# A change to a kernel

A Trainium2 kernel in raw Bass. Each change is traced through the code before it is run; then its result is given, and at the end why.

## The kernel

This version passes the check below. Parts that the changes do not touch are left out, as marked.

~~~python
from contextlib import ExitStack
import concourse.bass as bass
from concourse import mybir
P = 128
CH = 4
SRC = CH
NB = 8
REL = 16
PARTS = 3
# ... lines 10 to 17 stand in the diff
BF16 = mybir.dt.bfloat16
I32 = mybir.dt.int32
U32 = mybir.dt.uint32
U8 = mybir.dt.uint8
AX_X = mybir.AxisListType.X
def need(eng, sem, count):
    if isinstance(count, int) and count <= 0:
        return
    eng.wait_ge(sem, count)
class Chain:
    def __init__(self, eng, sem):
        self.eng, self.sem, self.count = eng, sem, 0
    def mark(self, ins):
        ins.then_inc(self.sem, 1)
        self.count += 1
        return self.count
    def need(self, at):
        self.eng.wait_ge(self.sem, at)
    def link(self, ins):
        self.need(self.mark(ins))
def gnn_kernel(nc, x, src_cols, dst_cols, dst_next_cols, dst_rows, dst_prev_rows, type_line,
               weight_cols, pool_w, pool_b, ln_pool_g, ln_pool_b, final_w, final_b, ln_final_g, ln_final_b,
               coeff_raw, weight, comp, bias, out):
    N, D = x.shape
    TILES = src_cols.shape[1]
    EP = TILES * P
    ROWS = CH * P
    DENSE = -(-N // ROWS)
    TAIL = (N - (DENSE - 1) * ROWS) // CH
    EDGE = -(-TILES // CH)
# ... lines 48 to 59 stand in the diff
        def sem(name):
            return ctx.enter_context(nc.semaphore(name))
        ident = sb("ident", [P, P])
        part_id = sb("part_id", [P, 1])
        row_mean = sb("row_mean", [P, 16])
        w_cen = sb("w_cen", [P, 12, D])
        vec_raw = sb("vec_raw", [P, 7, D])
        vec_cen = sb("vec_cen", [P, 3, D])
        bias3 = sb("bias3", [PARTS, CH * D], BF16)
# ... lines 69 to 80 stand in the diff
        src_i = sb("src_i", [P, TILES], I32)
        dst_i = sb("dst_i", [P, TILES], I32)
        dst_n = sb("dst_n", [P, TILES], I32)
        scat_i = sb("scat_i", [P, TILES], I32)
        same_next = sb("same_next", [P, TILES])
        e_scale = sb("e_scale", [P, TILES])
# ... lines 87 to 93 stand in the diff
        carry_col = sb("carry_col", [TILES, 1])
        same_rows = sb("same_rows", [TILES, P], U8)
        rows = sb("rows", [P, SLOTS, CH + 1, D])
        x_dst = sb("x_dst", [P, SLOTS, D])
        xT = sb("xT", [P, 2, CH + 1, D])
        pooled = sb("pooled", [P, 2, D])
        work = sb("work", [P, 8 * CH, D])
        agg_now = sb("agg_now", [P, 2, CH, D])
        outb = sb("outb", [P, 2, CH, D])
# ... lines 103 to 108 left out
        y_root = sb("y_root", [P, EDGE * CH * D])
        w_raw = y_root[:, 0:12 * D].rearrange("p (w d) -> p w d", w=12)
        zero = pooled[:, 0, :]
        x1 = work[:, 0:2 * CH, :].rearrange("p (b c) d -> p b c d", b=2)
# ... lines 113 to 123 stand in the diff
        y_rows = agg_now[:, 1, :, :].rearrange("p (b t) d -> p b t d", b=2)
        ps = ctx.enter_context(nc.psum_tensor("ps", [P, 8, 512], F32))
        def banks(a, n):
            return ps[:, a:a + n, :].rearrange("p b n -> p (b n)")
# ... lines 128 to 158 stand in the diff
        def is_group(c, k):
            return 0 <= c - k < GROUPS
        def is_dense(c, k):
            return 0 <= c - k < DENSE
        def is_tile(c, k):
            return 0 <= c - k < TILES
        def since(c, first, every):
            assert (c - first) % every == 0
            return (c - first) // every
        block = ctx.enter_context(nc.Block())
        @block.sync
        def _(sp):
            def load(c):
                g, slot = c, c % SLOTS
# ... lines 173 to 181 left out
                sp.dma_start(into, of).then_inc(rows_in[slot], 16)
            sp.dma_start(w_raw[:, W_TOP, :], final_w[0:D, :]).then_inc(S["first_in"], 16)
            load(0)
            for tile, ap in ((d_cur, dst_rows), (d_prev, dst_prev_rows)):
                sp.dma_start(tile[:, :], ap).then_inc(S["rows_of_dst_in"], 16)
            sp.dma_start(w_raw[:, W_POOL, :], pool_w).then_inc(S["pool_in"], 16)
            def step(s):
# ... lines 189 to 192 left out
                if c == 0:
                    sp.wait_ge(S["mask_made"], 1)
                    sp.dma_start(mask_line.rearrange("o (t e) -> (o t) e", e=P), same_rows[:, :]).then_inc(S["mask_stored"], 16)
                    load(2)
                    sp.wait_ge(S["mask_stored"], 16)
                    sp.dma_start(same_prev[:, :], mask_line.broadcast_to([P, EP])).then_inc(S["masks_in"], 16)
                if c == 1:
                    for w, ap in ((W_BOT, final_w[D:2 * D, :]), (W_ROOT, weight[NB])):
                        sp.dma_start(w_raw[:, w, :], ap).then_inc(S["rest_in"], 16)
                    sp.dma_start(w_raw[:, W_BASE:W_BASE + NB, :], weight[0:NB].rearrange("b k n -> k b n")) \
                        .then_inc(S["bases_in"], 16)
                if is_tile(c, 0):
                    slot = c % SLOTS
                    sp.wait_ge(dst_in[slot], 16 * since(c + SLOTS, slot, SLOTS))
                    sp.dma_start(x_dst_table[:, bass.ds(s * D, D)], x_dst[:, slot, :]).then_inc(dst_stored[slot], 16)
                if c + 1 in (DENSE, DENSE + 2):
                    for j in range(SLOTS):
                        sp.wait_ge(dst_stored[j], 16 * (len(range(j, TILES, SLOTS)) - (c + 1 == DENSE)))
# ... lines 211 to 221 stand in the diff
                    b_ = x1[:, b, :, :].rearrange("p c d -> p (c d)")
                    tail = c - 4 == DENSE - 1
                    sp.dma_start(x1_tail if tail else x1_groups[s - 4], b_[0:TAIL] if tail else b_) \
                        .then_inc(x1_stored[b], 16)
                if is_dense(c, 7):
                    sp.wait_ge(S["dve_o"], s - 6)
                    b_ = outb[:, b, :, :].rearrange("p c d -> p (c d)")
# ... lines 229 to 236 stand in the diff
                pool.dma_start(tile[:, :], ap).then_inc(S["index_in"], 16)
            pool.memset(zero[:, :], 0.0).then_inc(S["const_ready"], 1)
            pool.memset(one[:, :], 1.0).then_inc(S["const_ready"], 1)
            pool.memset(ones3[:, :], 1.0).then_inc(S["const_ready"], 1)
            pool.memset(ones_sq[:, :], 1.0).then_inc(S["const_ready"], 1)
            pool.iota(part_id[:, :], [[0, 1]], base=0, channel_multiplier=1,
# ... lines 243 to 248 stand in the diff
            pool.wait_ge(S["index_in"], 16 * 2)
            last_node = pool.to_reg(N - 1)
            def indirect(*args):
                return pool.indirect_dma_start(*args, bounds_check=last_node, oob_is_err=False)
            def by(columns, t):
                return bass.IndirectOffsetOnAxis(ap=columns[:, t:t + 1].bitcast(U32), axis=0)
            def gather(rows_of, table, columns, t):
                return pool.indirect_dma_start(rows_of, None, table, by(columns, t))
            def gather_src(t):
                slot = t % SLOTS
                gather(rows[:, slot, SRC, :], x[:, :], src_i, t).then_inc(src_in[slot], 16)
            def gather_dst(t):
                slot = t % SLOTS
                indirect(x_dst[:, slot, :], None, x[:, :], by(dst_i, t)).then_inc(dst_in[slot], 16)
            def scale_src(t):
                slot = t % SLOTS
                pool.wait_ge(src_in[slot], 16 * (t // SLOTS + 1))
                r = rows[:, slot, SRC, :]
                pool.tensor_tensor(r, r, e_scale[:, t:t + 1].broadcast_to([P, D]), ALU.mult).then_inc(S["scaled"], 1)
# ... lines 268 to 273 left out
            def step(s):
# ... lines 275 to 277 left out
                if is_dense(s, 3):
                    pool.wait_ge(S["dve_t"], s - 2)
                    h = hn[:, (s - 3) % SLOTS, :, :]
                    pool.tensor_tensor(h, h, vec_raw[:, BET_F:BET_F + 1, :].broadcast_to([P, CH, D]),
                                       ALU.add).then_inc(S["pool_b"], 1)
                if is_tile(s, -3):
                    t = s + 3
                    if t >= SLOTS:
                        pool.wait_ge(dst_stored[t % SLOTS], 16 * since(t, t % SLOTS, SLOTS))
# ... lines 287 to 291 left out
                if is_group(s, 4) and not is_dense(s, 4):
                    d = s - 4 - DENSE
                    n = LAST_TILES if s - 4 == GROUPS - 1 else CH
                    if d == 0:
                        pool.wait_ge(S["scat_ready"], 1)
                        for j in range(2):
                            pool.wait_ge(x1_stored[j], 16 * (DENSE // 2))
# ... lines 299 to 305 left out
            n_even = len([g for g in range(EDGE) if (g + DENSE + 4) % 2 == 0])
            for b, n in ((0, n_even), (1, EDGE - n_even)):
                short = (GROUPS + 3) % 2 == b
                pool.wait_ge(x1_scattered[b], 16 * (n * CH - (CH - LAST_TILES) * short))
# ... lines 310 to 332 stand in the diff
        @block.tensor
        def _(pe):
            pe.wait_ge(S["ident_ready"], 1)
            pe.wait_ge(S["const_ready"], N_CONST)
            def step(s):
                c = s
                slot, b = c % SLOTS, c % 2
                if c == 5:
                    pe.wait_ge(S["root_ready"], 1)
                if is_group(c, 5):
# ... lines 343 to 345 left out
                    for m in range(CH):
                        last = pe.transpose(VT[:, cols(m, m + 1)], x1[:, 1 - b, m, :], ident[:, :])
                    last.then_inc(S["pe_c"], 1)
                if is_group(c, 6):
# ... lines 350 to 352 left out
                    elif c >= 8:
                        pe.wait_ge(S["act_o"], s - 7 - DENSE)
                    for m in range(CH):
                        last = pe.matmul(Y[b][:, cols(m, m + 1)], x1T[:, b, m, :], w_cen[:, W_ROOT, :],
                                         start=True, stop=True, skip_group_check=True)
                    last.then_inc(S["pe_d"], 1)
                if is_group(c, 0):
                    need(pe, S["act_a"], s)
                    pe.wait_ge(rows_in[slot], 16 * since(c + SLOTS, slot, SLOTS))
                    if is_tile(c, 0):
                        pe.wait_ge(*((S["first_scaled"], 1) if c == 0 else (S["scaled"], s)))
                    for m in range(CH + 1 if is_tile(c, 0) else CH):
                        last = pe.transpose(XT[:, cols(m, m + 1)], rows[:, slot, m, :], ident[:, :])
                    last.then_inc(S["pe_a"], 1)
                if c == 1:
                    pe.wait_ge(S["setup_dve"], 2)
                if is_group(c, 1):
# ... lines 370 to 372 left out
                    for m in range(CH):
                        last = pe.matmul(H[1 - b][:, cols(m, m + 1)], xT[:, 1 - b, m, :], w_cen[:, W_TOP, :],
                                         start=False, stop=is_dense(c, 1), skip_group_check=True)
                        if not is_dense(c, 1):
                            last = pe.matmul(H[1 - b][:, cols(m, m + 1)], agg_now[:, 1 - b, m, :],
                                             w_cen[:, W_BOT, :], start=False, stop=True, skip_group_check=True)
                    last.then_inc(S["pe_b"], 1)
                if is_tile(c, 2):
                    pe.wait_ge(S["dve_te"], s - 1)
                if is_tile(c, 4):
                    pe.wait_ge(S["dve_scan"], s - 3)
                if is_tile(c, 3):
# ... lines 385 to 387 left out
                    pe.matmul(PT, edge_beta3[:, :], ones3[:, :], start=True, stop=False, skip_group_check=True)
                    pe.matmul(PT, pooled[:, 1 - b, :], ident[:, :], start=False, stop=True, skip_group_check=True) \
                        .then_inc(S["pe_cp"], 1)
                if is_tile(c, 1):
# ... lines 392 to 397 stand in the diff
                pe.wait_ge(S["deg_dve"], 1)
                pe.matmul(GT[0:1, 0:TILES], seg[:, 1, P - 1:P], ident[0:TILES, 0:TILES], start=True, stop=True)
                pe.matmul(GT[0:1, P:P + TILES], seg[:, 2, P - 1:P], ident[0:TILES, 0:TILES], start=True, stop=True) \
# ... lines 401 to 405 left out
            def to_columns():
                pe.wait_ge(S["deg_dve"], 3)
                pe.transpose(GT[:, 0:TILES], seg[:, 4, :], ident[0:TILES, 0:TILES]).then_inc(S["deg_pe"], 1)
# ... lines 409 to 413 left out
            beside = {1: ends, 2: carries, 3: to_columns, 4: root_column_sums}
            for s in range(LAST_A + 1):
                step(s)
            pe.wait_ge(S["act_o"], EDGE)
# ... lines 418 to 464 stand in the diff
        @block.scalar
        def _(act):
            vectors = (final_b, bias, pool_b, ln_final_g, ln_final_b, ln_pool_g, ln_pool_b)
            def vector_in(v, landed):
                act.dma_start(vec_raw[:, v, :], vectors[v].broadcast_to([P, D])).then_inc(landed, 16)
            act.dma_start(soft[:, 0:1], coeff_raw.broadcast_to([P, 1])).then_inc(S["coeff_in"], 16)
# ... lines 471 to 477 left out
            act.wait_ge(S["soft_act"], 1)
            nc.scalar.activation(soft[:, 3:4], soft[:, 2:3], ACT.Ln, bias=1.0).then_inc(S["soft_act"], 1)
            nc.scalar.activation(soft[:, 6:7], soft[:, 2:3], ACT.Sqrt)
# ... lines 481 to 488 stand in the diff
                def squared(bank, kind):
                    for m in range(CH):
                        last = nc.scalar.activation(junk[:, kind * CH + m, :], bank[:, cols(m, m + 1)], ACT.Square,
# ... lines 492 to 502 left out
                    nc.scalar.activation(st[:, 7, :], st[:, 6, :], ACT.Sqrt).then_inc(S["act_q"], 1)
                if is_dense(c, 6):
                    act.wait_ge(S["pe_d"], s - 5)
# ... lines 506 to 511 stand in the diff
                    act.wait_ge(S["act_q"], s - 1)
                    act.wait_ge(S["dve_m"], s - 3)
                    need(act, S["pe_c"], s - 5)
                    if is_dense(c, 6):
                        act.wait_ge(x1_stored[b], 16 * since(c, 4 + b, 2))
                    elif is_group(c, 6):
                        act.wait_ge(x1_scattered[b], 16 * CH * since(c, DENSE + 4 + (b + DENSE + 4) % 2, 2))
                    for m in range(X1_ACT):
                        last = nc.scalar.activation(x1[:, b, m, :], hn[:, (c - 4) % SLOTS, m, :], ACT.Identity,
                                                    bias=st[:, 3, TOP + m:TOP + m + 1],
                                                    scale=st[:, 7, RES + m:RES + m + 1])
                    last.then_inc(S["act_x"], 1)
# ... lines 524 to 530 left out
                if is_group(c, 0):
# ... lines 532 to 535 left out
                    n = CH + 1 if is_tile(c, 0) else CH
                    if not is_dense(c, 0):
                        act.wait_ge(S["dve_scan"], min((c - DENSE + 1) * CH, TILES))
# ... lines 539 to 544 stand in the diff
                step(s)
            def step_c(s):
                c = s
                b = c % 2
# ... lines 549 to 565 stand in the diff
                step_c(s)
        @block.vector
        def _(dve):
# ... lines 569 to 573 left out
            def centre(to, of, mean):
                n = to.shape[1]
                own.link(dve.tensor_reduce(mean, of, AX_X, ALU.add))
                own.link(dve.tensor_scalar(mean, mean, 1.0 / D, None, ALU.mult))
                own.mark(dve.tensor_tensor(to, of, mean.unsqueeze(2).broadcast_to([P, n, D]), ALU.subtract))
# ... lines 579 to 600 stand in the diff
                own.link(dve.tensor_copy(high, whole))
                own.link(dve.scalar_tensor_tensor(less, high, part_mask[0:PARTS, 0, 1:2], whole, ALU.mult, ALU.add))
                own.link(dve.tensor_copy(mid, less))
                own.link(dve.scalar_tensor_tensor(last, mid, part_mask[0:PARTS, 0, 2:3], less, ALU.mult, ALU.add))
# ... lines 605 to 624 left out
            dve.tensor_tensor(same_rows[:, :], d_cur[:, :], d_prev[:, :], ALU.is_equal).then_inc(S["mask_made"], 1)
# ... lines 626 to 632 left out
            dve.tensor_tensor(w_cen[:, 1:2, :], w_raw[:, 1:2, :], row_mean[:, 1:2].unsqueeze(2).broadcast_to([P, 1, D]),
                              ALU.subtract).then_inc(S["setup_dve"], 1)
            same, pos, run, deg = (seg[:, k, :] for k in (0, 1, 2, 3))
            def runs_in_rows():
# ... lines 637 to 640 left out
                dve.tensor_tensor_scan(pos, deg, deg, 0.0, ALU.mult, ALU.add).then_inc(S["deg_dve"], 1)
            def bottom_and_root():
# ... lines 643 to 648 left out
                dve.tensor_tensor(w_cen[:, W_BOT:W_ROOT + 1, :], w_raw[:, W_BOT:W_ROOT + 1, :],
                                  row_mean[:, W_BOT:W_ROOT + 1].unsqueeze(2).broadcast_to([P, 2, D]),
                                  ALU.subtract).then_inc(S["root_centred"], 1)
            def root_with_bias():
# ... lines 653 to 660 left out
            def ends_and_beta():
                edge_beta()
                tile_ends()
# ... lines 664 to 670 stand in the diff
                own.link(dve.tensor_copy(carry[:, 1, 0:TILES], GT[0:1, P:P + TILES]))
                dve.tensor_tensor_scan(carry[:, 2, 1:TILES], carry[:, 1, 0:TILES - 1], carry[:, 0, 0:TILES - 1], 0.0,
                                       ALU.mult, ALU.add).then_inc(S["deg_dve"], 1)
            def inverse_degrees():
                dve.wait_ge(S["deg_pe"], 2)
                own.link(dve.tensor_copy(carry_col[:, :], GT[0:TILES, 0:1]))
                own.link(dve.scalar_tensor_tensor(pos, run, carry_col[:, 0:1], pos, ALU.mult, ALU.add))
                own.link(dve.tensor_scalar(deg, pos, 1.0, None, ALU.add))
                dve.reciprocal(seg[:, 4, :], deg).then_inc(S["deg_dve"], 1)
            def degree_columns():
# ... lines 681 to 715 stand in the diff
                own.mark(dve.scalar_tensor_tensor(st[:, 1, a:b], m2e, D * LN_EPS, m2o, ALU.add, ALU.add))
                return at
            def spread(a, b):
# ... lines 719 to 724 left out
            def step(s):
# ... lines 726 to 731 left out
                if stats:
                    own.need(own.count)
                    first = moments(RES, TOP)
                    own.mark(dve.tensor_tensor(st[:, 3, RES:TOP], bn[:, RES:TOP, 1], bn[:, RES:TOP, 4], ALU.add))
                    read_at = own.count
                if fresh:
# ... lines 738 to 740 left out
                    dve.scalar_tensor_tensor(h, h, 0.0, rows[:, (c - 3) % SLOTS, 0:CH, :].rearrange("p c d -> p (c d)"),
                                             ALU.max, ALU.add).then_inc(S["dve_v"], 1)
                if stats:
                    own.need(first)
                    at = spread(RES, TOP)
# ... lines 746 to 754 left out
                    at = variance(RES, TOP)
# ... lines 756 to 763 left out
                if is_tile(c, 4):
# ... lines 765 to 769 left out
                    dve.tensor_tensor_scan(agg_line[:, bass.ds((s - 4) * P, P)], same_prev[:, bass.ds((s - 4) * P, P)],
                                           PT, before, ALU.mult, ALU.max).then_inc(S["dve_scan"], 1)
                if stats:
                    dve.wait_ge(S["act_q"], s - 1)
                if is_group(c, 4):
                    need(dve, S["act_x"], s - 4)
                    dve.scalar_tensor_tensor(st[:, 3, TOP:TOP + CH], st[:, 3, RES:TOP], -0.5, st[:, 7, RES:TOP],
                                             ALU.mult, ALU.mult).then_inc(S["dve_m"], 1)
                if is_tile(c, 2):
                    need(dve, S["pe_cp"], s - 3)
                    dve.scalar_tensor_tensor(pooled[:, b, :], HE, st[:, 7, EDG:EDG + 1],
                                             vec_raw[:, GAM_P, :], ALU.mult, ALU.mult).then_inc(S["dve_te"], 1)
                if is_group(c, 2):
                    for m in range(CH):
                        last = dve.scalar_tensor_tensor(hn[:, (c - 2) % SLOTS, m, :], H[b][:, cols(m, m + 1)],
# ... lines 785 to 788 left out
                    last.then_inc(S["dve_t"], 1)
                stats_of(2)
                stats_of(3)
                if is_dense(c, 7):
                    if c >= 9:
                        dve.wait_ge(out_stored[b], 16 * since(c, 8 - b, 2))
# ... lines 795 to 802 left out
                if is_group(c, 4):
                    dve.wait_ge(S["dve_m"], s - 3)
                    need(dve, S["pe_c"], s - 5)
                    if is_dense(c, 6):
                        dve.wait_ge(x1_stored[b], 16 * since(c, 4 + b, 2))
                    elif is_group(c, 6):
                        dve.wait_ge(x1_scattered[b], 16 * CH * since(c, DENSE + 4 + (b + DENSE + 4) % 2, 2))
                    for m in range(X1_ACT, CH):
                        last = dve.scalar_tensor_tensor(x1[:, b, m, :], hn[:, (c - 4) % SLOTS, m, :],
                                                        st[:, 7, RES + m:RES + m + 1],
                                                        st[:, 3, TOP + m:TOP + m + 1].broadcast_to([P, D]),
                                                        ALU.mult, ALU.add)
# ... lines 815 to 824 stand in the diff
            def step_c(s):
                c = s
                b = c % 2
# ... lines 828 to 849 stand in the diff
                    dve.wait_ge(S["dve_y"], s - 3)
                    for n in range(PAIR):
                        at = own.mark(dve.bn_stats(bn[:, n, :], y_rows[:, b, n, :]))
                product(0)
                if last_pair:
                    own.need(at)
                    at = moments(0, PAIR)
                if 0 <= c - 3 < PAIRS:
                    dve.wait_ge(S["pe_m"], s - 2)
                    need(dve, S["pe_s"], s - 4)
                    need(dve, S["dve_sum"], s - 3)
                    first = 0.0 if c == 3 else sums[:, b, PAIR - 1, D - 1:D]
                    dve.tensor_tensor_scan(sums[:, 1 - b, :, :].rearrange("p t d -> p (t d)"),
                                           same_prev[:, bass.ds((s - 3) * PAIR * P, PAIR * P)],
                                           MT[1 - b][:, 0:PAIR * D], first, ALU.mult, ALU.add) \
                       .then_inc(S["dve_sum"], 1)
                if last_pair:
                    own.need(at)
                    at = spread(0, PAIR)
                product(1)
                if last_pair:
# ... lines 871 to 873 left out
                    dve.reciprocal(st[:, 6, 0:PAIR], st[:, 5, 0:PAIR]).then_inc(S["dve_r"], 1)
            for s in range(LAST_C + 1):
                step_c(s)
def kernel(x, src, dst, edge_type_16, edge_weight, L0_gnn_pool_w, L0_gnn_pool_b, L0_gnn_ln_pool_g,
# ... lines 878 to 883 left out
    N, E = x.shape[0], src.shape[0]
# ... lines 885 to 915 left out
~~~

## The check

Each version is built for the chip and then run in the instruction-level simulator with its race detector on. The run must end, and the outputs must be finite and agree with the reference within bounds. A version can fail by a data race, a semaphore race, a deadlock, NaN or inf, wrong values, a read of memory that it has not written, or a refusal by the build. The simulator fills memory that was never written with NaN and refuses most reads of bytes that still belong to an earlier tile.

## Change 1, to the kernel above

~~~diff
--- before.py
+++ after.py
@@ -10,8 +10,12 @@
 LN_EPS = 1e-5
 SKIP = 1 << 20
 SLOTS = 4
-TYPE_TILES = 2 * SLOTS
+TYPE_TILES = 8
+LINE_BLOCKS = 4
+GATHER_SLOTS = 8
+OUT_LAG = 6
 PAIR = 2
+COEF_SLOTS = 3
 ALU = mybir.AluOpType
 ACT = mybir.ActivationFunctionType
 F32 = mybir.dt.float32
@@ -48,12 +52,17 @@
     GROUPS = DENSE + EDGE
     LAST_TILES = TILES - (EDGE - 1) * CH
     PAIRS = TILES // PAIR
+    BLOCKS = -(-TILES // TYPE_TILES)
+    LINES = -(-BLOCKS // LINE_BLOCKS)
+    LINE_STEP = EDGE // 6
+    TYPE_STEP = GROUPS - 13
     assert DENSE == TILES and D == P and (N - (DENSE - 1) * ROWS) % CH == 0 and TILES % PAIR == 0
     LAST_A = GROUPS + 6
     LAST_C = PAIRS + 3
     x1_table = nc.dram_tensor("x1_table", [N, D], F32).ap()
     mask_line = nc.dram_tensor("mask_line", [1, TILES * P], U8).ap()
     x_dst_table = nc.dram_tensor("x_dst_table", [P, TILES * D], F32).ap()
+    coef_line = nc.dram_tensor("coef_line", [TILES, NB, P], F32).ap()
     with ExitStack() as ctx:
         def sb(name, shape, dt=F32):
             return ctx.enter_context(nc.sbuf_tensor(name, shape, dt))
@@ -69,12 +78,11 @@
         pool_bias3 = sb("pool_bias3", [PARTS, D], BF16)
         edge_beta3 = sb("edge_beta3", [PARTS, D], BF16)
         ones3 = sb("ones3", [PARTS, P], BF16)
-        comp_raw = sb("comp_raw", [PARTS * REL, NB])
-        comp_split = sb("comp_split", [PARTS * REL, PARTS, NB], BF16)
-        comp_rest = sb("comp_rest", [PARTS * REL, 2, NB])
-        comp_rep = sb("comp_rep", [PARTS * REL, NB, P], BF16)
+        comp_blocks = sb("comp_blocks", [P, TYPE_TILES * NB])
+        rel_row = sb("rel_row", [P, REL])
+        types_i = sb("types_i", [TILES, P], I32)
+        types_f = sb("types_f", [TILES, P])
         part_mask = sb("part_mask", [P, 2, PARTS])
-        rel_id = sb("rel_id", [PARTS * REL, 1])
         one = sb("one", [P, 1])
         ones_sq = sb("ones_sq", [P, P])
         soft = sb("soft", [P, 7])
@@ -87,7 +95,7 @@
         e_weight = sb("e_weight", [P, TILES])
         inv_deg = sb("inv_deg", [P, TILES])
         same_prev = sb("same_prev", [P, EP], U8)
-        onehot = sb("onehot", [PARTS * REL, EP], BF16)
+        coefs = sb("coefs", [P, COEF_SLOTS, PAIR, NB, P])
         d_cur = sb("d_cur", [TILES, P], I32)
         d_prev = sb("d_prev", [TILES, P], I32)
         carry = sb("carry", [1, 3, P])
@@ -113,11 +121,15 @@
         x1T = work[:, 2 * CH:4 * CH, :].rearrange("p (b c) d -> p b c d", b=2)
         hn = work[:, 4 * CH:8 * CH, :].rearrange("p (b c) d -> p b c d", b=4)
         agg_line = agg_all[:, :, :].rearrange("p t d -> p (t d)")
-        types = y_root[0:PARTS * REL, 24 * D:24 * D + TYPE_TILES * P].bitcast(I32)
+        onehot = y_root[:, (EDGE - 4) * CH * D:(EDGE - 4) * CH * D + TILES * REL]
+        onehot_t = x_dst[:, :, :].rearrange("p s d -> p (s d)")
+        line_rows = outb[0:TYPE_TILES * NB, :, :, :].rearrange("p b c d -> p b (c d)")
         def bias_rows(k, n):
             return y_root[0:PARTS, (12 + 2 * k) * D:(12 + 2 * k + n) * D].rearrange("p (v d) -> p v d", v=n)
         def bias_halves(k, n):
             return y_root[0:PARTS, (20 + k) * D:(20 + k) * D + n * D // 2].bitcast(BF16).rearrange("p (v d) -> p v d", v=n)
+        gathered = rows[:, :, :, :].rearrange("p s c d -> p (s c) d")
+        out_tiles = outb[:, :, :, :].rearrange("p b c d -> p (b c) d")
         seg = agg_now[0:TILES, :, :, :].rearrange("p b c d -> p (b c) d")
         prod = work[:, :, :].rearrange("p (b m t) d -> p b m t d", b=2, m=NB)
         sums = agg_now[:, 0, :, :].rearrange("p (b t) d -> p b t d", b=2)
@@ -128,31 +140,38 @@
         XT, H = banks(0, 2), [banks(2, 1), banks(3, 1)]
         VT, HE, PT = banks(4, 1), ps[:, 5, 0:D], ps[:, 5, D:2 * D]
         Y = [banks(6, 1), banks(7, 1)]
-        CB = [banks(0, 2), banks(2, 2)]
         HALF = NB // 2
-        GT, MT, ST = banks(4, 1), [banks(5, 1), banks(6, 1)], banks(7, 1)
+        GT, GX, MT, ST = banks(4, 1), [banks(4, 1), banks(5, 1)], [banks(2, 1), banks(3, 1)], [banks(6, 1), banks(7, 1)]
+        TY = banks(5, 1)
         names = ("first_in", "pool_in", "rest_in", "coeff_in", "e_weight_in", "vectors_in", "bases_in", "rows_of_dst_in", "index_in", "edges_in", "mask_made", "mask_stored",
-                 "masks_in", "types_in", "onehot", "comp_ready", "const_ready", "ident_ready", "scat_ready",
+                 "masks_in", "types_in", "comp_in", "types_cast", "types_t", "onehot_made", "onehot_pe", "onehot_copied", "line_pe", "line_made", "const_ready", "ident_ready", "scat_ready",
                  "setup_dve", "bases_dve", "soft_dve", "soft_act", "pe_a", "act_a", "pe_b", "pe_e", "act_h", "dve_q", "act_q", "dve_m",
                  "dve_t", "dve_te", "pool_b", "beta_ready", "act_e", "scaled", "first_scaled", "e_ready", "dve_v", "dve_x", "act_x", "dve_o", "pe_c", "pe_cp", "act_c", "dve_scan", "pe_d",
                  "act_y", "act_o", "dve_own", "deg_dve", "deg_pe", "root_centred", "col_sums", "root_ready", "c_own", "pe_g", "act_g",
-                 "pe_cb", "dve_prod", "pe_m", "dve_y", "dve_sum", "pe_s", "dve_r", "act_r", "act_out")
+                 "dve_prod", "pe_m", "dve_y", "dve_sum", "pe_s", "dve_r", "act_r", "act_out")
         S = {n: sem(n) for n in names}
         def sems(name, n):
             return [sem(f"{name}{j}") for j in range(n)]
         rows_in, dst_in, src_in = sems("rows_in", SLOTS), sems("dst_in", SLOTS), sems("src_in", SLOTS)
         dst_stored = sems("dst_stored", SLOTS)
         x1_stored, x1_scattered, out_stored = sems("x1_stored", 2), sems("x1_scattered", 2), sems("out_stored", 2)
-        x1_in, out_scattered = sems("x1_in", SLOTS), sems("out_scattered", SLOTS)
+        x1_in, out_scattered = sems("x1_in", GATHER_SLOTS), sems("out_scattered", SLOTS)
+        line_stored, coefs_in = sems("line_stored", LINES), sems("coefs_in", COEF_SLOTS)
         full = (DENSE - 1) * ROWS
         x_groups, x1_groups, out_groups = (
             t[0:full, :].rearrange("(g p c) d -> g p (c d)", p=P, c=CH) for t in (x, x1_table, out))
         x_tail, x1_tail, out_tail = (t[full:N, :].rearrange("(p c) d -> p (c d)", c=CH) for t in (x, x1_table, out))
         W_TOP, W_POOL, W_BOT, W_ROOT, W_BASE = 0, 1, 2, 3, 4
         GAM_F, BET_F, GAM_P, BET_P = 3, 4, 5, 6
-        N_CONST = 7
+        N_CONST = 9
         X1_ACT = CH - 1
-        TYPE_PARTS = -(-TILES // TYPE_TILES)
+        def line_of(c, k):
+            r, rest = divmod(c - TYPE_STEP - 2 - k, LINE_STEP)
+            return r if rest == 0 and 0 <= r < LINES else None
+        def blocks_of(r):
+            return range(r * LINE_BLOCKS, min((r + 1) * LINE_BLOCKS, BLOCKS))
+        def tiles_of(block):
+            return min(TYPE_TILES, TILES - block * TYPE_TILES)
         RES, TOP, ROOT, EDG = 0, CH, 2 * CH, 3 * CH
         def cols(a, b):
             return slice(a * D, b * D)
@@ -211,11 +230,13 @@
                 if is_group(c, -1) and c + 1 >= SLOTS:
                     sp.wait_ge(S["dve_v"], s - 2)
                     load(c + 1)
-                if c % TYPE_TILES == 0 and is_tile(c, 0):
-                    n = min(TYPE_TILES, TILES - c)
-                    need(sp, S["onehot"], s // SLOTS)
-                    sp.dma_start(types[:, 0:n * P], type_line[:, bass.ds(s * P, n * P)]
-                                 .broadcast_to([PARTS * REL, n * P])).then_inc(S["types_in"], 16)
+                if c == 3:
+                    sp.dma_start(types_i[:, :], type_line.rearrange("o (t e) -> (o t) e", e=P)) \
+                        .then_inc(S["types_in"], 16)
+                    sp.wait_ge(S["const_ready"], N_CONST)
+                    for k in range(TYPE_TILES):
+                        sp.dma_start(comp_blocks[k * REL:(k + 1) * REL, k * NB:(k + 1) * NB], comp) \
+                            .then_inc(S["comp_in"], 16)
                 if is_dense(c, 4):
                     sp.wait_ge(S["act_x"], s - 3)
                     sp.wait_ge(S["dve_x"], s - 3)
@@ -229,8 +250,22 @@
                     tail = c - 7 == DENSE - 1
                     sp.dma_start(out_tail if tail else out_groups[s - 7], b_[0:TAIL] if tail else b_) \
                         .then_inc(out_stored[b], 16)
+                r = line_of(c, 3)
+                if r is not None:
+                    sp.wait_ge(S["line_made"], r + 1)
+                    for j, k in enumerate(blocks_of(r)):
+                        n = tiles_of(k)
+                        sp.dma_start(coef_line[k * TYPE_TILES:k * TYPE_TILES + n].rearrange("t b e -> (t b) e"),
+                                     line_rows[0:n * NB, r % 2, j * P:(j + 1) * P]).then_inc(line_stored[r], 16)
             for s in range(LAST_A + 1):
                 step(s)
+            for q in range(PAIRS):
+                r = q * PAIR // (TYPE_TILES * LINE_BLOCKS)
+                sp.wait_ge(line_stored[r], 16 * len(blocks_of(r)))
+                need(sp, S["dve_prod"], 2 * (q - COEF_SLOTS + 1))
+                sp.dma_start(coefs[:, q % COEF_SLOTS, :, :, :].rearrange("p t b e -> p (t b e)"),
+                             coef_line[q * PAIR:(q + 1) * PAIR].rearrange("(o t) b e -> o (t b e)", o=1)
+                             .broadcast_to([P, PAIR * NB * P])).then_inc(coefs_in[q % COEF_SLOTS], 16)
         @block.gpsimd
         def _(pool):
             for tile, ap in ((src_i, src_cols), (dst_i, dst_cols)):
@@ -243,6 +278,9 @@
                       allow_small_or_imprecise_dtypes=True).then_inc(S["const_ready"], 1)
             pool.memset(agg_all[:, TILES:EDGE * CH, :], 0.0).then_inc(S["const_ready"], 1)
             pool.memset(carry[:, :, :], 0.0).then_inc(S["const_ready"], 1)
+            pool.memset(comp_blocks[:, :], 0.0).then_inc(S["const_ready"], 1)
+            pool.iota(rel_row[:, :], [[1, REL]], base=0, channel_multiplier=0,
+                      allow_small_or_imprecise_dtypes=True).then_inc(S["const_ready"], 1)
             pool.wait_ge(S["const_ready"], N_CONST)
             pool.affine_select(out=ident[:, :], in_=zero[:, :], compare_op=ALU.not_equal, fill=1.0, base=0,
                                pattern=[[-1, P]], channel_multiplier=1).then_inc(S["ident_ready"], 1)
@@ -310,23 +348,23 @@
             for j in range(2):
                 pool.wait_ge(out_stored[j], 16 * (DENSE // 2))
             def gather_x1(q):
-                slot = q % SLOTS
+                slot = q % GATHER_SLOTS
                 for n in range(PAIR):
-                    gather(rows[:, slot, n, :], x1_table[:, :], src_i, q * PAIR + n) \
+                    gather(gathered[:, slot * PAIR + n, :], x1_table[:, :], src_i, q * PAIR + n) \
                         .then_inc(x1_in[slot], 16)
-            for q in range(2):
+            for q in range(GATHER_SLOTS - 1):
                 gather_x1(q)
             def step_c(s):
-                if s + 2 < PAIRS:
-                    need(pool, S["pe_g"], s - 1)
-                    gather_x1(s + 2)
-                if 0 <= s - 4 < PAIRS:
-                    pool.wait_ge(S["act_out"], s - 3)
+                ahead, done = s + GATHER_SLOTS - 1, s - OUT_LAG
+                if ahead < PAIRS:
+                    need(pool, S["pe_g"], s)
+                    gather_x1(ahead)
+                if 0 <= done < PAIRS:
+                    pool.wait_ge(S["act_out"], done + 1)
                     for n in range(PAIR):
-                        indirect(out[:, :], by(scat_i, (s - 4) * PAIR + n),
-                                 outb[:, s % 2, PAIR * (s // 2 % 2) + n, :], None) \
-                            .then_inc(out_scattered[s % SLOTS], 16)
-            for s in range(LAST_C + 1):
+                        indirect(out[:, :], by(scat_i, done * PAIR + n), out_tiles[:, done % SLOTS * PAIR + n, :], None) \
+                            .then_inc(out_scattered[done % SLOTS], 16)
+            for s in range(PAIRS + OUT_LAG):
                 step_c(s)
             for j in range(SLOTS):
                 pool.wait_ge(out_scattered[j], 16 * PAIR * len(range(j, PAIRS, SLOTS)))
@@ -392,6 +430,27 @@
                     pe.matmul(HE, ones3[:, :], pool_bias3[:, :], start=True, stop=False, skip_group_check=True)
                     pe.matmul(HE, xT[:, 1 - b, SRC, :], w_cen[:, W_POOL, :],
                               start=False, stop=True, skip_group_check=True).then_inc(S["pe_e"], 1)
+                if c == TYPE_STEP:
+                    pe.wait_ge(S["types_cast"], 1)
+                    pe.wait_ge(S["dve_scan"], TILES)
+                    pe.transpose(TY[:, 0:TILES], types_f[:, :], ident[0:TILES, 0:TILES]).then_inc(S["types_t"], 1)
+                r = line_of(c, 0)
+                if r is not None:
+                    pe.wait_ge(S["onehot_made"], 1)
+                    need(pe, S["line_made"], r)
+                    for j, k in enumerate(blocks_of(r)):
+                        n = tiles_of(k) * REL
+                        last = pe.transpose(TY[0:n, cols(j, j + 1)],
+                                            onehot[:, k * TYPE_TILES * REL:k * TYPE_TILES * REL + n], ident[:, :])
+                    last.then_inc(S["onehot_pe"], 1)
+                r = line_of(c, 2)
+                if r is not None:
+                    pe.wait_ge(S["onehot_copied"], r + 1)
+                    pe.wait_ge(S["comp_in"], 16 * TYPE_TILES)
+                    n = len(blocks_of(r))
+                    k = tiles_of(blocks_of(r)[-1])
+                    pe.matmul(TY[0:k * NB, 0:n * P], comp_blocks[0:k * REL, 0:k * NB], onehot_t[0:k * REL, 0:n * P],
+                              start=True, stop=True).then_inc(S["line_pe"], 1)
                 if c in beside:
                     beside[c]()
             def ends():
@@ -418,47 +477,30 @@
             pe.wait_ge(S["dve_o"], DENSE)
             pe.wait_ge(S["dve_scan"], TILES)
             pe.wait_ge(S["dve_t"], GROUPS)
-            pe.wait_ge(S["onehot"], 2 * TYPE_PARTS)
-            pe.wait_ge(S["comp_ready"], 1)
+            pe.wait_ge(S["line_made"], LINES)
             def step_c(s):
                 c = s
-                slot, b = c % SLOTS, c % 2
-                def coefficients(at, h):
-                    for m in range(HALF):
-                        last = pe.matmul(CB[h][:, cols(PAIR * m, PAIR * (m + 1))], comp_rep[:, h * HALF + m, :],
-                                         onehot[:, bass.ds(at * PAIR * P, PAIR * P)], start=True, stop=True,
-                                         skip_group_check=True)
-                    last.then_inc(S["pe_cb"], 1)
-                def bases(first, last):
-                    for m in range(first, last):
-                        if m == HALF - 1:
-                            pe.wait_ge(S["dve_prod"], 2 * (s - 1))
-                        done = pe.matmul(MT[b][:, 0:PAIR * D], w_cen[:, W_BASE + m, :],
+                b = c % 2
+                if c < PAIRS:
+                    slot = c % GATHER_SLOTS
+                    need(pe, S["act_g"], s - 1)
+                    pe.wait_ge(x1_in[slot], 16 * PAIR * (c // GATHER_SLOTS + 1))
+                    for n in range(PAIR):
+                        last = pe.transpose(GX[b][:, cols(n, n + 1)], gathered[:, slot * PAIR + n, :], ident[:, :])
+                    last.then_inc(S["pe_g"], 1)
+                if 0 <= c - 2 < PAIRS:
+                    pe.wait_ge(S["dve_prod"], 2 * (s - 1))
+                    need(pe, S["dve_sum"], s - 3)
+                    for m in range(NB):
+                        last = pe.matmul(MT[b][:, 0:PAIR * D], w_cen[:, W_BASE + m, :],
                                          prod[:, b, m, :, :].rearrange("p t d -> p (t d)"),
                                          start=(m == 0), stop=(m == NB - 1), skip_group_check=True)
-                    return done
-                if 0 <= c - 2 < PAIRS:
-                    pe.wait_ge(S["dve_prod"], 2 * (s - 1) - 1)
-                    need(pe, S["dve_sum"], s - 4)
-                    bases(0, HALF)
-                if 0 <= c - 1 < PAIRS:
-                    coefficients(s - 1, 1)
-                if 0 <= c - 2 < PAIRS:
-                    bases(HALF, NB).then_inc(S["pe_m"], 1)
-                if c < PAIRS:
-                    need(pe, S["act_g"], s)
-                    pe.wait_ge(x1_in[slot], 16 * PAIR * since(c + SLOTS, slot, SLOTS))
-                    for n in range(PAIR):
-                        last = pe.transpose(GT[:, cols(n, n + 1)], rows[:, slot, n, :], ident[:, :])
-                    last.then_inc(S["pe_g"], 1)
-                if c < PAIRS:
-                    need(pe, S["dve_prod"], 2 * (s - 1) + 1)
-                    coefficients(s, 0)
+                    last.then_inc(S["pe_m"], 1)
                 if 0 <= c - 3 < PAIRS:
                     pe.wait_ge(S["dve_sum"], s - 2)
-                    need(pe, S["dve_y"], s - 3)
+                    need(pe, S["dve_y"], s - 4)
                     for n in range(PAIR):
-                        last = pe.transpose(ST[:, cols(n, n + 1)], sums[:, 1 - b, n, :], ident[:, :])
+                        last = pe.transpose(ST[1 - b][:, cols(n, n + 1)], sums[:, 1 - b, n, :], ident[:, :])
                     last.then_inc(S["pe_s"], 1)
             for s in range(LAST_C + 1):
                 step_c(s)
@@ -481,8 +523,6 @@
             def later_loads():
                 vector_in(1, S["rest_in"])
                 act.dma_start(dst_n[:, :], dst_next_cols).then_inc(S["edges_in"], 16)
-                for k in range(PARTS):
-                    act.dma_start(comp_raw[k * REL:(k + 1) * REL, :], comp).then_inc(S["edges_in"], 16)
             def step(s):
                 c = s
                 b = c % 2
@@ -506,6 +546,8 @@
                     squared(Y[b], 1).then_inc(S["act_y"], 1)
                 elif is_group(c, 6):
                     act.wait_ge(S["pe_d"], s - 5)
+                    if c - 6 - DENSE == EDGE - 4:
+                        act.wait_ge(S["onehot_pe"], LINES)
                     nc.scalar.copy(y_root[:, bass.ds((s - 6 - DENSE) * CH * D, CH * D)], Y[b]) \
                         .then_inc(S["act_o"], 1)
                 if is_group(c, 4):
@@ -539,6 +581,17 @@
                         nc.scalar.copy(agg_now[:, b, :, :], agg_all[:, bass.ds((s - DENSE) * CH, CH), :])
                     nc.scalar.copy(xT[:, b, 0:n, :].rearrange("p c d -> p (c d)"), XT[:, cols(0, n)]) \
                         .then_inc(S["act_a"], 1)
+                r = line_of(c, 3)
+                if r is not None:
+                    act.wait_ge(S["line_pe"], r + 1)
+                    if r == 0:
+                        for j in range(2):
+                            act.wait_ge(out_stored[j], 16 * (DENSE // 2))
+                    if r >= 2:
+                        act.wait_ge(line_stored[r - 2], 16 * len(blocks_of(r - 2)))
+                    n = len(blocks_of(r)) * P
+                    k = tiles_of(blocks_of(r)[-1]) * NB
+                    nc.scalar.copy(line_rows[0:k, r % 2, 0:n], TY[0:k, 0:n]).then_inc(S["line_made"], 1)
                 if c == 0:
                     later_loads()
             for s in range(LAST_A + 1):
@@ -549,17 +602,18 @@
                 if c < PAIRS:
                     act.wait_ge(S["pe_g"], s + 1)
                     need(act, S["dve_prod"], 2 * (s - 1))
-                    nc.scalar.copy(xT[:, b, 0:PAIR, :].rearrange("p c d -> p (c d)"), GT[:, 0:PAIR * D]) \
+                    nc.scalar.copy(xT[:, b, 0:PAIR, :].rearrange("p c d -> p (c d)"), GX[b][:, 0:PAIR * D]) \
                         .then_inc(S["act_g"], 1)
                 if 0 <= c - 4 < PAIRS:
+                    q = c - 4
                     act.wait_ge(S["dve_r"], s - 3)
                     need(act, S["act_out"], s - 4)
                     nc.scalar.activation(st[:, 7, 0:PAIR], st[:, 6, 0:PAIR], ACT.Sqrt).then_inc(S["act_r"], 1)
                     act.wait_ge(S["act_r"], s - 3)
-                    if c >= 8:
-                        act.wait_ge(out_scattered[c % SLOTS], 16 * PAIR * since(c, 4 + c % SLOTS, SLOTS))
+                    if q >= SLOTS:
+                        act.wait_ge(out_scattered[q % SLOTS], 16 * PAIR * (q // SLOTS))
                     for n in range(PAIR):
-                        last = nc.scalar.activation(outb[:, b, PAIR * (c // 2 % 2) + n, :], y_rows[:, b, n, :],
+                        last = nc.scalar.activation(out_tiles[:, q % SLOTS * PAIR + n, :], y_rows[:, b, n, :],
                                                     ACT.Copy, scale=st[:, 7, n:n + 1])
                     last.then_inc(S["act_out"], 1)
             for s in range(LAST_C + 1):
@@ -579,22 +633,6 @@
             dve.wait_ge(S["const_ready"], N_CONST)
             for k in (1, 2):
                 own.mark(dve.tensor_scalar(part_mask[:, 0, k:k + 1], part_id[:, :], float(k), -1.0, ALU.is_ge, ALU.mult))
-            def comp_masks():
-                own.mark(dve.tensor_scalar(part_mask[:, 1, 0:1], part_id[:, :], float(REL), None, ALU.is_lt))
-                own.mark(dve.tensor_scalar(part_mask[:, 1, 2:3], part_id[:, :], float(2 * REL), None, ALU.is_ge))
-                own.link(dve.tensor_scalar(part_mask[:, 1, 1:2], part_id[:, :], float(REL), None, ALU.is_ge))
-                own.link(dve.tensor_tensor(part_mask[:, 1, 1:2], part_mask[:, 1, 1:2], part_mask[:, 1, 2:3],
-                                           ALU.subtract))
-            def split3(value, parts, rem, masks, n):
-                own.link(dve.tensor_copy(parts[0], value))
-                own.link(dve.tensor_tensor(rem[0], value, parts[0], ALU.subtract))
-                own.link(dve.tensor_copy(parts[1], rem[0]))
-                own.link(dve.tensor_tensor(rem[1], rem[0], parts[1], ALU.subtract))
-                own.link(dve.tensor_copy(parts[2], rem[1]))
-                own.link(dve.tensor_scalar(rem[0], parts[0], masks[0:n, 0:1], None, ALU.mult))
-                for k in range(1, PARTS):
-                    own.link(dve.scalar_tensor_tensor(rem[0], parts[k], masks[0:n, k:k + 1], rem[0],
-                                                      ALU.mult, ALU.add))
             def split_bias(n):
                 whole, less, last = (bias_rows(k, n) for k in range(3))
                 high, mid = (bias_halves(k, n) for k in range(2))
@@ -664,7 +702,6 @@
             def degrees_and_root():
                 inverse_degrees()
                 bottom_and_root()
-            K3 = PARTS * REL
             def tile_ends():
                 dve.wait_ge(S["deg_pe"], 1)
                 own.mark(dve.tensor_scalar(carry[:, 0, 0:TILES], GT[0:1, 0:TILES], 1.0, None, ALU.add))
@@ -681,35 +718,33 @@
                 dve.wait_ge(S["deg_pe"], 3)
                 dve.tensor_copy(inv_deg[:, :], GT[:, 0:TILES]).then_inc(S["deg_dve"], 1)
                 dve.wait_ge(S["index_in"], 16 * 2)
-                dve.wait_ge(S["edges_in"], 16 * (1 + PARTS))
+                dve.wait_ge(S["edges_in"], 16)
                 own.link(dve.tensor_tensor(same_next[:, :], dst_i[:, :], dst_n[:, :], ALU.is_equal))
                 dve.scalar_tensor_tensor(scat_i[:, :], same_next[:, :], float(SKIP), dst_i[:, :],
                                          ALU.mult, ALU.add).then_inc(S["scat_ready"], 1)
-            def columns_and_ids():
-                degree_columns()
-                relation_ids()
             def bases():
                 dve.wait_ge(S["bases_in"], 16)
                 centre(w_cen[:, W_BASE:W_BASE + NB, :], w_raw[:, W_BASE:W_BASE + NB, :], row_mean[:, 4:4 + NB])
-            def basis_coefficients():
-                split3(comp_raw[:, :], [comp_split[:, k, :] for k in range(PARTS)],
-                       [comp_rest[:, k, :] for k in range(2)], part_mask[:, 1, :], K3)
-                dve.tensor_copy(comp_rep[:, :, :], comp_rest[:, 0, :].unsqueeze(2).broadcast_to([K3, NB, P])) \
-                    .then_inc(S["comp_ready"], 1)
-            def relation_ids():
-                comp_masks()
-                own.link(dve.tensor_scalar(rel_id[:, :], part_mask[0:K3, 1, 1:2], -float(REL), part_id[0:K3, :],
-                                           ALU.mult, ALU.add))
-                own.link(dve.scalar_tensor_tensor(rel_id[:, :], part_mask[0:K3, 1, 2:3], -float(2 * REL),
-                                                  rel_id[:, :], ALU.mult, ALU.add))
-            def one_hot(c):
-                s = c
-                n = min(TYPE_TILES, TILES - c)
-                dve.wait_ge(S["types_in"], 16 * (c // TYPE_TILES + 1))
-                dve.tensor_scalar(onehot[:, bass.ds(s * P, n * P)], types[:, 0:n * P], rel_id[:, 0:1], None,
-                                  ALU.is_equal).then_inc(S["onehot"], 2)
-            beside = {0: runs_in_rows, 1: ends_and_beta, 2: degrees_and_root, 3: columns_and_ids, 4: root_with_bias,
-                      5: bases, GROUPS + 3: basis_coefficients}
+            def types_to_float():
+                dve.wait_ge(S["types_in"], 16)
+                dve.tensor_copy(types_f[:, :], types_i[:, :]).then_inc(S["types_cast"], 1)
+            def one_hot():
+                dve.wait_ge(S["types_t"], 1)
+                dve.tensor_tensor(onehot.rearrange("p (t r) -> p t r", r=REL),
+                                  TY[:, 0:TILES].unsqueeze(2).broadcast_to([P, TILES, REL]),
+                                  rel_row[:, :].unsqueeze(1).broadcast_to([P, TILES, REL]), ALU.is_equal) \
+                    .then_inc(S["onehot_made"], 1)
+            def one_hot_rows(r):
+                if r == 0:
+                    for j in range(SLOTS):
+                        dve.wait_ge(dst_stored[j], 16 * len(range(j, TILES, SLOTS)))
+                dve.wait_ge(S["onehot_pe"], r + 1)
+                need(dve, S["line_pe"], r)
+                n = len(blocks_of(r)) * P
+                k = tiles_of(blocks_of(r)[-1]) * REL
+                dve.tensor_copy(onehot_t[0:k, 0:n], TY[0:k, 0:n]).then_inc(S["onehot_copied"], 1)
+            beside = {0: runs_in_rows, 1: ends_and_beta, 2: degrees_and_root, 3: degree_columns, 4: root_with_bias,
+                      5: bases, 6: types_to_float, TYPE_STEP + 1: one_hot}
             def moments(a, b):
                 me, m2e, mo, m2o = (bn[:, a:b, k] for k in (1, 2, 4, 5))
                 at = own.mark(dve.tensor_tensor(st[:, 0, a:b], me, mo, ALU.subtract))
@@ -815,10 +850,11 @@
                         if m < CH - 1:
                             own.mark(last)
                     last.then_inc(S["dve_x"], 1)
-                if c % TYPE_TILES == SLOTS and is_tile(c, SLOTS):
-                    one_hot(c - SLOTS)
                 if c in beside:
                     beside[c]()
+                r = line_of(c, 1)
+                if r is not None:
+                    one_hot_rows(r)
             for s in range(LAST_A + 1):
                 step(s)
             own = Chain(dve, S["c_own"])
@@ -828,22 +864,23 @@
                 last_pair = 0 <= c - 4 < PAIRS
                 def product(h):
                     if 0 <= c - 1 < PAIRS:
-                        dve.wait_ge(S["pe_cb"], 2 * (s - 1) + h + 1)
+                        q = c - 1
                         if h == 0:
+                            dve.wait_ge(coefs_in[q % COEF_SLOTS], 16 * (q // COEF_SLOTS + 1))
                             dve.wait_ge(S["act_g"], s)
-                            need(dve, S["pe_m"], s - 3)
-                        both = xT[:, 1 - b, 0:PAIR, :].rearrange("p t d -> p (t d)")
+                            need(dve, S["pe_m"], s - 2)
+                        half = slice(h * HALF, (h + 1) * HALF)
                         dve.tensor_tensor(
-                            prod[:, 1 - b, h * HALF:(h + 1) * HALF, :, :].rearrange("p m t d -> p m (t d)"),
-                            CB[h].rearrange("p (m n) -> p m n", m=HALF),
-                            both.unsqueeze(1).broadcast_to([P, HALF, PAIR * D]), ALU.mult) \
+                            prod[:, 1 - b, half, :, :],
+                            coefs[:, q % COEF_SLOTS, :, half, :].rearrange("p t m d -> p m t d"),
+                            xT[:, 1 - b, 0:PAIR, :].unsqueeze(1).broadcast_to([P, HALF, PAIR, D]), ALU.mult) \
                            .then_inc(S["dve_prod"], 1)
                 if last_pair:
                     dve.wait_ge(S["pe_s"], s - 3)
                     need(dve, S["act_out"], s - 5)
                     for n in range(PAIR):
                         t = (s - 4) * PAIR + n
-                        last = dve.scalar_tensor_tensor(y_rows[:, b, n, :], ST[:, cols(n, n + 1)],
+                        last = dve.scalar_tensor_tensor(y_rows[:, b, n, :], ST[b][:, cols(n, n + 1)],
                                                         inv_deg[:, bass.ds(t, 1)], y_root[:, bass.ds(t * D, D)],
                                                         ALU.mult, ALU.add)
                     last.then_inc(S["dve_y"], 1)
~~~

### Trace

1. Hunks in order.
- Constants: TYPE_TILES=8, LINE_BLOCKS=4, GATHER_SLOTS=8, OUT_LAG=6, COEF_SLOTS=3.
- BLOCKS, LINES, LINE_STEP, TYPE_STEP and the DRAM tensor `coef_line` are new.
- SBUF: the comp_* tiles, `rel_id` and the old onehot go. `comp_blocks`, `rel_row`, `types_i`, `types_f` and `coefs` come.
- Aliases: `onehot` in y_root, `onehot_t` in x_dst, `line_rows` and `out_tiles` in outb, `gathered` in rows.
- PSUM: TY is bank 5, GX banks 4/5, MT banks 2/3, ST banks 6/7; CB is gone.
- SP: types and comp loads, line stores, coefs loads.
- Pool: two more constants, deeper gathers, later scatters.
- PE: type transposes, line matmuls, a new step_c.
- ACT: an onehot wait, line copies, GX, out_tiles.
- DVE: one_hot, one_hot_rows, product from coefs, ST[b].

2. Sizes. TILES is not printed. TILES is even, `agg_all[:, TILES:EDGE*CH]` is non-empty, and d_cur has TILES partitions. TILES=98 fits and serves as the example: EDGE=25, GROUPS=123, BLOCKS=13, LINES=4, LINE_STEP=4, TYPE_STEP=110, PAIRS=49. SBUF in that case: removed onehot 25088 plus about 2.2 KB; added 24576+256+64+512+512=25920. It shrinks.

3. Constants. zero, one, ones3, ones_sq, part_id, agg_all and carry make 7. The comp_blocks memset and the rel_row iota make 9 = N_CONST. SP waits for 9 before the eight comp DMAs, and PE waits `comp_in` 16*8=128, the full count.

4. Can TY meet HE/PT in bank 5? PE step 110 waits `dve_scan` >= TILES, reached at DVE step 101, after the last PT read. `types_t` then gates one_hot at DVE step 111, and `onehot_made` gates the PE overwrite at step 112. Bank 5 is handed over cleanly.

5. Line pipeline. Line 0: PE transposes 112, DVE copy 113, PE matmul 114, ACT copy and SP store 115. Line 1 begins at PE 116 with `need(line_made, 1)`, supplied by ACT 115. Line 3: PE 124, ACT 127, within LAST_A=129. A LINE_STEP below 3 would put the wait ahead of its own matmul on PE; with 4 there is no cycle. The last block has 2 tiles: n=32, onehot columns 1536:1568, k*NB=16 output rows. Lines 0 to 2 have 512 columns, one bank.

6. onehot in y_root starts at column 21*512. ACT reaches group 21 at step 125 and waits `onehot_pe` >= 4, given at PE 124. onehot_t waits for all `dst_stored`, and later for `need(line_pe, r)`. Both aliases close.

7. line_rows is outb partitions 0:64, half r%2. Line 0 waits for both `out_stored`, 49*16 each, complete at SP step 104. ACT line 2 waits `line_stored[0]` and line 3 waits `line_stored[1]`. Nothing in phase A waits for `line_stored[2]` or `[3]`; the question is who does before outb is reused.

8. rows reuse. `gathered` has 20 tiles and 16 are used. The prefetch q=0..6 follows the pool's x1_scattered waits. Those need the last x1, which follows the last dve_v and the PE transposes behind it. Step s fills slot (s+7)%8=(s-1)%8 after pe_g>=s, the count after q=s-1. x1_in waits 32*(c//8+1). Sound.

9. GX: q=s into bank b needs act_g s-1, meaning q=s-2 has been copied. MT: q=c-2 needs dve_sum c-3, meaning q=c-4 has been scanned. ST: q=c-3 in ST[1-b] needs dve_y c-4, meaning q=c-5; DVE reads ST[b] one step later, the same bank. Phase C start waits dve_t GROUPS for banks 2/3, act_o and dve_o for 6/7, and line_made LINES for 5. No bank conflict appears.

10. Products. prod[1-b] for q=c-1 waits pe_m c-2, covering q=c-3. The coefs view t m d -> m t d is [P,4,2,128], matching xT broadcast and prod. Slot q%3 is refilled after dve_prod 2(q-2), both halves of q-3. Values: comp_blocks is (t r) by (t b), so the matmul row is t*NB+b and column is the edge, as coef_line expects.

11. Scatter. ACT q writes out slot q%4 after out_scattered of q-4, issued at pool step q+2. The pool loop runs PAIRS+6 steps, so done reaches 48. No cycle: pool s needs act_out s-5 from ACT step s-2, with gathers already ahead.

12. Back to outb. In phase C ACT step 4 (q=0) writes `out_tiles[:, 0..1, :]`, i.e. outb half 0, columns 0:256 of line_rows. For q=0 the waits of its branch are dve_r and act_r; the `need` on act_out has count 0, and `if q >= SLOTS` adds nothing. Line 2's store reads `line_rows[0:64, 0, j*P:...]`, the same bytes for j=0,1. For q=2, tiles 4 and 5 are half 1, columns 0:256, which line 3's DMA reads.

13. Is there an indirect order? dve_r follows pe_s, dve_sum, pe_m, dve_prod, then `coefs_in[0]`. SP issues coefs q=0 after `line_stored[0]` only, since r=q*2//32=0 for q 0..15. `line_stored[2]` is waited on at q=32 and `[3]` at q=48, and q=32 itself needs dve_prod 60, long after ACT wrote q=0. PE's `line_made` >= LINES says the copies into outb ended, not that the DMAs read them. The pool waits only for out_stored and x1_scattered. SP's issue order puts the line stores before the coefs loads, but the Trainium skill's DMA page says completion is not FIFO per issuing engine and that the completion semaphore is the ordering to use. ACT's write is thus unordered with the store's read.

14. Dependence on size: whenever LINE_STEP is at least 3, EDGE>=18, so TILES>=69 and LINES>=3. The last two lines always lack a wait before q=0 and q=2, so the gap does not depend on 98. Smaller sizes with a LINE_STEP of 1 or 2 would deadlock instead.

15. Weighing: all ring counts and banks close. The outb handover from line_rows to out_tiles has no wait on the last two line_stored semaphores. Stores finish well ahead in time, so values would likely be right, but a detector of unordered accesses should report it. The forecast is a data race on outb. The remaining doubt is whether the detector counts a same-queue later DMA as ordering the earlier ones.

Verdict before the run: it fails with a data race (chance of passing: 20 in 100).

### Result

The version passed the check. It also gave the right result on a Trainium2 chip.

## Why change 1 passed

A near version failed with a data race:

~~~text
RaceCondition: Single-core race (core 0)
WRITE(work) without proper synchronization with prior op READ(work) which is PE instruction #2711, but this WRITE is only synchronized with PE instructions through #2710.
Prior Instruction I-7045 :  PE Matmult wait:S[dve_prod]>=2 out=[dt.float32@ps_set+1024:[[4096, 128], [1, 256]]] in=[dt.float32@work_set:[[4096, 128], [1, 256]], dt.float32@w_cen_set+512:[[1536, 128], [1, 128]]] start_tensor_calc=True stop_tensor_calc=False tile_size=(128, 128) tile_position=(0, 0) 
[cut]
~~~

From that version to this one:

~~~diff
--- before.py
+++ after.py
@@ -869,5 +869,5 @@
                             dve.wait_ge(coefs_in[q % COEF_SLOTS], 16 * (q // COEF_SLOTS + 1))
                             dve.wait_ge(S["act_g"], s)
-                            need(dve, S["pe_m"], s - 3)
+                            need(dve, S["pe_m"], s - 2)
                         half = slice(h * HALF, (h + 1) * HALF)
                         dve.tensor_tensor(
~~~

The tightest line is in `product`: `need(dve, S["pe_m"], s - 2)`. At DVE step s it writes `prod[:, 1 - b]` for pair s-1. The previous user of that half is pair s-3, whose matmuls bring `pe_m` to s-2.

The near version waited for s-3. At s=3 that is 0, so `need` emits nothing. Its message names a WRITE of `work`, which holds `prod`, against PE matmul #2711. That matmul waits `S[dve_prod]>=2` and writes at ps+1024, bank 2, which fits the first matmul of pair 0. The DVE step is likely 3, since the message cuts off the writer.

The old kernel had s-3 too. There `pe_cb` protected it: PE issued `coefficients(s, 0)` after the bases of pair s-2, and the product waited for that count. The `act_g` wait protected it too, since PE issued the transposes of pair s after those bases. Loading `coefs` by DMA removed the first order, and moving the transposes ahead of the basis matmuls in `step_c` removed the second.

The `outb` handover also holds by a printed chain. SP issues every line store before the first `coefs` load. That load covers 128 partitions, so by the DMA page it likely runs on all 16 engines. Within one queue of one SDMA engine, a later descriptor's completion means earlier ones have finished reading. `coefs_in[0]` then reaches ACT through `dve_prod`, `pe_m`, `dve_sum`, `pe_s`, `dve_y` and `dve_r`. How the detector models this is not printed.

The trace in hindsight. Step 13 went wrong: "ACT's write is thus unordered with the store's read." It took non-FIFO completion per issuing engine as no order at all. The DMA page's example is a later k = 1 DMA against an earlier k = 16 one.

For one queue of one SDMA engine the page guarantees that an earlier descriptor has finished reading when a later one completes. A write after a read needs only that. The page's semaphore increment also lands after every earlier write of that engine. The `coefs` load has 128 as its slowest dimension on both sides, so k = 16 could be worked out from `.broadcast_to([P, PAIR * NB * P])` and the line-store loop above it. Step 13 had already listed the chain from `coefs_in[0]`.

Step 15's reason, "no wait on the last two line_stored semaphores", is true but does not make a race. Step 7 calls `out_stored` "complete at SP step 104"; for 98 tiles the last store is only issued there. Step 12 says that line 3's DMA reads columns 0:256; for 98 tiles line 3 has one block, so its store reads only columns 0:128.

Step 10 closed the `prod` reuse correctly, but did not note that the removed `pe_cb` wait, and the old place of the transposes behind `act_g`, had covered it before.

To carry over. When a buffer passes from a DMA's read to an engine's write, check whether the writer waits, even indirectly, on a later DMA of the same queue that uses all the earlier one's engines: that orders the read. When a PE stage that fed a wait is removed or moved, recount the buffer-reuse waits it had covered.
